# A change to a kernel

A Trainium2 kernel in raw Bass for eight cores. Each change is traced through the code before it is run; then its result is given, and at the end why.

## The inputs

From the reference program:

~~~python
kernel_name = 'mk_adj_preln_d4_adj_r2_ff6ac5'
~~~

The reference program's inputs, by name, type and shape, before any split over the cores:

~~~text
x: float32 [8, 1024, 128]
adj: int32 [1024, 1024]
L0_gnn_Wq: float32 [128, 128]
L0_gnn_bq: float32 [128]
L0_gnn_Wk: float32 [128, 128]
L0_gnn_bk: float32 [128]
L0_gnn_Wv: float32 [128, 128]
L0_gnn_bv: float32 [128]
L0_gnn_Wo: float32 [128, 128]
L0_gnn_bo: float32 [128]
L0_gnn_gamma: float32 [128]
L0_gnn_beta: float32 [128]
L1_gnn_W: float32 [128, 128]
L1_gnn_a: float32 [256, 1]
L2_gnn_W: float32 [128, 128]
L2_gnn_a: float32 [256, 1]
L3_gnn_mlp1_w: float32 [128, 256]
L3_gnn_mlp1_b: float32 [256]
L3_gnn_mlp2_w: float32 [256, 128]
L3_gnn_mlp2_b: float32 [128]
L3_gnn_W_fc: float32 [256, 256]
L3_gnn_a_fc: float32 [512, 1]
L3_gnn_W_hand: float32 [128, 128]
L3_gnn_a_hand: float32 [256, 1]
~~~

## The kernel

This version passes the check below. Parts that the changes do not touch are left out, as marked.

~~~python
import math
from contextlib import ExitStack
import concourse.bass as bass
from concourse import mybir
F32 = mybir.dt.float32
F32R = mybir.dt.float32r
BF16 = mybir.dt.bfloat16
I32 = mybir.dt.int32
ALU = mybir.AluOpType
ACT = mybir.ActivationFunctionType
AX_X = mybir.AxisListType.X
P = 128
N = 1024
F = 128
NT = N // P
PAIRS = NT // 2
PW = 2 * P
HEADS = 4
D = F // HEADS
HALF = 512
HALF_TILES = HALF // P
QC = 4
PIECES = ((0, HALF, 8, 0), (HALF, PW, 4, 8), (HALF + PW, PW, 4, 12))
UNITS = 16
GROUPS = ((0, 4), (4, 4), (8, 4), (12, 2), (14, 2))
LAST = 2
ADJ_RING = 4
PARTS = 4
WARM = 8
# ... lines 30 to 35 stand in the diff
SLOPE = 0.2
STEEP = 1.0 - SLOPE
FAR = 1.0e30
LOWEST = -3.0e38
CLIP = 10.0
LOWEST_WEIGHT = math.exp(-2.0 * CLIP)
SCORE_SCALE = 1.0 / math.sqrt(D)
S1, MINUS_S1, STEEP_S1 = F, F + 1, F + 2
FE = F + 3
def layout(widths):
    at, out = 0, {}
    for name, w in widths:
        out[name] = slice(at, at + w)
        at += w
    return out, at
FIRST, FIRST_W = layout([("wq", F), ("wk", F), ("wv", F), ("bv", F), ("bq", 1), ("bk", 1)])
LATER, LATER_W = layout(
    [("wo", F), ("bo", F), ("gamma", F), ("beta", F)]
    + [(f"{w}{g}", n) for g in range(GATS) for w, n in (("W", FE), ("WT", F), ("a", 2))]
    + [("w1", W2), ("b1", 2), ("wfc", 2 * (W2 + 1)), ("wfcT", 2 * W2), ("afc", 4), ("w2", 2 * F), ("b2", 1)])
class Core:
    def __init__(self, nc, ctx):
        self.nc, self.ctx = nc, ctx
        self.sems = 0
    def sb(self, name, shape, dt=F32, ctx=None):
        return (ctx or self.ctx).enter_context(self.nc.sbuf_tensor(name, shape, dt))
    def sem(self, name):
        self.sems += 1
        return self.nc.alloc_semaphore(name)
class Norm:
    def __init__(self, c, tag, x, y, x_ready, ctx=None, by_act=0):
        self.x, self.y, self.x_ready = x, y, x_ready
        self.stats = c.sb(f"{tag}_stats", [P, NT, 6], F32, ctx)
        self.mv = c.sb(f"{tag}_mean_var", [P, NT, 2], F32, ctx)
        self.var_eps = c.sb(f"{tag}_var_eps", [P, NT], F32, ctx)
        self.rstd = c.sb(f"{tag}_rstd", [P, NT], F32, ctx)
        self.stats_made = c.sem(f"{tag}_stats_made")
        self.mv_made = c.sem(f"{tag}_mv_made")
        self.eps_added = c.sem(f"{tag}_eps_added")
        self.rstd_made = c.sem(f"{tag}_rstd_made")
        self.y_made = c.sem(f"{tag}_y_made")
        self.by_act = by_act
        if by_act:
# ... lines 79 to 105 left out
    def vector_minus_mr(self, dve, t0, t1):
        dve.wait_ge(self.rstd_made, t1)
        dve.scalar_tensor_tensor(out=self.minus_mr[:, t0:t1], in0=self.mv[:, t0:t1, 0], scalar=-1.0,
                                 in1=self.rstd[:, t0:t1], op0=ALU.mult, op1=ALU.mult).then_inc(self.minus_mr_made, t1 - t0)
    def scalar_relu_scale(self, act, t):
        act.wait_ge(self.minus_mr_made, t + 1)
        act.activation(self.y[:, t, :], self.x[:, t, :], ACT.Relu, bias=self.minus_mr[:, t:t + 1],
                       scale=self.rstd[:, t:t + 1]).then_inc(self.y_relu_made, 1)
    def wait_y(self, eng, tiles):
        if tiles <= self.by_act:
            eng.wait_ge(self.y_relu_made, tiles)
        else:
            eng.wait_ge(self.y_made, tiles - self.by_act)
class Gat:
# ... lines 120 to 158 left out
    def tensor_turn(self, pe, p):
# ... lines 160 to 162 left out
        for q in range(2):
            last = pe.transpose(self.prep(p)[0][:, q * P:(q + 1) * P], self.norm.y[:, 2 * p + q, :], self.w["ident"])
# ... lines 165 to 168 left out
    def tensor_s2(self, pe, p):
        pe.wait_ge(self.hT_made, p + 1)
        if self.shares(p):
            pe.wait_ge(self.H_made, p - self.preps + 1)
        pe.matmul(self.prep(p)[0][:, 0:PW], self.w["s2_wide"][:, self.k, :], self.hT[:, p * PW:(p + 1) * PW], start=True,
                  stop=True).then_inc(self.s2_done, 1)
    def tensor_H(self, pe, p):
        if self.shares(p):
            pe.wait_ge(self.H_made, p - self.preps + 1)
        if self.kind == "hand" and p < self.own:
            pe.wait_ge(self.s2_made, p + 1)
        for q in range(2):
            t = 2 * p + q
            last = pe.matmul(self.prep(p)[1][:, q * FE:(q + 1) * FE], self.hT[:, t * P:(t + 1) * P],
                             self.w["later"][:, LATER[f"W{self.k}"]], start=True, stop=True)
        last.then_inc(self.H_done, 1)
    def tensor_products(self, pe, p):
        self.tensor_s2(pe, p)
        self.tensor_H(pe, p)
    def scalar_s2(self, act, p):
        act.wait_ge(self.s2_done, p + 1)
        act.activation(self.s2row[:, p * PW:(p + 1) * PW], self.prep(p)[0][:, 0:PW], ACT.Copy).then_inc(self.s2_made, 1)
    def scalar_H(self, act, p):
        act.wait_ge(self.H_done, p + 1)
        act.activation(self.H[:, 2 * p:2 * p + 2, :], self.prep(p)[1][:, 0:2 * FE].rearrange("p (t f) -> p t f", t=2),
                       ACT.Copy).then_inc(self.H_made, 1)
    def scalar_products(self, act, p):
        self.scalar_s2(act, p)
        self.scalar_H(act, p)
    def vector_max(self, dve, t):
        if t == 0:
            dve.wait_ge(self.s2_made, PAIRS)
# ... lines 201 to 293 left out
    def scalar(self, act, early, late):
        for t in range(NT + 7):
# ... lines 296 to 304 left out
            late(t)
    def tensor_turned(self, pe, t):
        pe.wait_ge(self.pr_made, t + 1)
        if t == 0:
            pe.wait_ge(self.H_made, PAIRS)
        if t >= 2:
            pe.wait_ge(self.prT_made, t - 1)
        for j in range(NT):
            last = pe.transpose(self.turned(t)[:, j * P:(j + 1) * P], self.m["pr"][:, t % 3, j * P:(j + 1) * P],
                                self.w["ident"])
        last.then_inc(self.turn_done, 1)
    def tensor_warm(self, pe):
        for made in (1, 2):
            pe.wait_ge(self.H_made, PAIRS)
            pe.wait_ge(self.y_max, made)
            for j in range(WARM):
                pe.transpose(self.turned(0)[:, 0:P], self.w["ident"], self.w["ident"])
# ... lines 322 to 329 left out
    def tensor(self, pe, early, late):
        self.tensor_warm(pe)
        for t in range(NT + 7):
# ... lines 333 to 337 left out
            late(t)
# ... lines 339 to 343 left out
class Fc:
# ... lines 345 to 390 left out
    def tensor_turn(self, pe, p):
# ... lines 392 to 394 left out
        for q in range(2):
            last = pe.transpose(self.yT_ps(p)[:, q * P:(q + 1) * P], self.norm.y[:, 2 * p + q, :], self.w["ident"])
# ... lines 397 to 413 left out
    def tensor_H(self, pe, t):
        pe.wait_ge(self.o1_made, 2 * (t // 2) + 2)
        if 1 <= t < 4:
            pe.wait_ge(self.H_made, t)
        wfc = self.w["later"][:, LATER["wfc"]].rearrange("p (c n) -> p c n", c=2)
        for c in range(2):
            last = pe.matmul(self.H_ps(t), self.o1T[:, c, t * P:(t + 1) * P], wfc[:, c, :], start=(c == 0), stop=(c == 1))
        last.then_inc(self.H_done, 1)
    def scalar_H(self, act, t):
        act.wait_ge(self.H_done, t + 1)
        act.activation(self.H[:, t, 0:W2 + 1], self.H_ps(t), ACT.Copy).then_inc(self.H_made, 1)
# ... lines 425 to 453 left out
    def scalar_factors(self, act):
        act.wait_ge(self.mG_made, 2)
        act.wait_ge(self.f1_made, PAIRS)
# ... lines 457 to 514 left out
    def scalar(self, act, hand):
        self.scalar_factors(act)
        for t in range(NT + 4):
# ... lines 518 to 522 left out
            if 0 <= p < PAIRS and t % 2 == 0:
                self.scalar_o2T(act, p)
            p = (t - 5) // 2
            if 0 <= p < PAIRS and t % 2 == 1:
# ... lines 527 to 529 left out
    def tensor_weigh(self, pe, t):
        if t >= 4:
            pe.wait_ge(self.v_made, t - 3)
        for j in range(NT):
            if t % HALF_TILES == 0:
                pe.wait_ge(self.prT_made, t // HALF_TILES * NT + j + 1)
            last = pe.matmul(self.acc(t), self.prT[:, j, t * P:(t + 1) * P], self.H[:, j, 1:W2 + 2], start=(j == 0),
                             stop=(j == NT - 1))
        last.then_inc(self.acc_done, 1)
    def tensor_gT(self, pe, t):
        pe.wait_ge(self.g_made, t + 1)
        if t >= 2:
            pe.wait_ge(self.g2T_made, t - 1)
        for c in range(2):
            last = pe.transpose(self.gT_ps(t)[:, c, :], self.g[:, t % 3, c * P:(c + 1) * P], self.w["ident"])
        last.then_inc(self.gT_done, 1)
    def tensor_mlp2(self, pe, p):
        pe.wait_ge(self.g2T_made, 2 * p + 2)
        if 1 <= p < PAIRS - 1:
            pe.wait_ge(self.o2_made, p)
        w2 = self.w["later"][:, LATER["w2"]].rearrange("p (c n) -> p c n", c=2)
        for c in range(2):
            last = pe.matmul(self.m2_ps(p), w2[:, c, :], self.g2T[:, c, p * PW:(p + 1) * PW], start=(c == 0), stop=(c == 1))
        last.then_inc(self.m2_done, 1)
    def tensor_nat(self, pe, p):
        pe.wait_ge(self.o2T_made, p + 1)
        for q in range(2):
            t = 2 * p + q
            last = pe.transpose(self.m2_ps(p)[:, q * P:(q + 1) * P], self.o2T[:, t * P:(t + 1) * P], self.w["ident"])
        last.then_inc(self.nat_done, 1)
    def tensor(self, pe, hand):
        pe.wait_ge(self.w["ones_made"], 1)
        for t in range(NT + 4):
            if t < NT:
                self.tensor_weigh(pe, t)
            if 0 <= t - 2 < NT:
                self.tensor_gT(pe, t - 2)
            p = (t - 4) // 2
            if 0 <= p < PAIRS and t % 2 == 0:
                self.tensor_mlp2(pe, p)
            p = (t - 5) // 2
            if 0 <= p < PAIRS and t % 2 == 1:
                hand.tensor_s2(pe, p)
                self.tensor_nat(pe, p)
                hand.tensor_H(pe, p)
class Jobs:
    def __init__(self):
        self.pre = [("turn", 0, 0), ("q", 0, 0), ("k", 0, 0), ("v", 0, 0), ("turn", 1, 0)]
# ... lines 578 to 584 stand in the diff
            self.at[u] += [("sumsT", g, 0)]
            self.late[u] += [("rows", g, 0)]
            for i in range(QC):
                if (g, i // 2) != (2, 1):
# ... lines 589 to 600 stand in the diff
    def full(self, job):
        return self.index[job] + 1
    def used(self, job):
        return self.banks[:self.index[job] + 1].count(self.bank(job))
def group_of(u):
    g = max(g for g, (start, _) in enumerate(GROUPS) if start <= u)
    return g, u - GROUPS[g][0]
def part_number(g, i):
    wanted = [(g, i) for g, (_, n) in enumerate(GROUPS) for i in range(n) if (g, i) not in TOTAL_OF]
    return wanted.index((g, i))
TOTAL_OF = {(0, 0): 0, (2, 0): 1, (3, 0): 0}
ADDS = [7, 10, 11]
CONTEXT_OUT = {("R", 2, 3): UNITS - 2, ("R", 3, 0): UNITS - 1, ("O", 1, 0): UNITS}
class Attention:
    def __init__(self, c, tmp, tag, x, x_out, norm, y, ps, w, clip_high, adj, first, nbias):
        sb = lambda name, shape, dt=F32: c.sb(f"{tag}_{name}", shape, dt, tmp)
        self.x, self.x_out, self.norm, self.y = x, x_out, norm, y
        self.psum = ps
        self.scores, self.sums = ps[:, 0:4, :], ps[:, 5, :]
        self.w, self.adj, self.first, self.nbias = w, adj, first, nbias
        flat = clip_high[:].rearrange("p t n -> p (t n)")
        self.high_wide = flat[:, 0:NT * HALF].rearrange("p (c n) -> p c n", n=HALF)
        self.high_narrow = flat[:, NT * HALF:NT * N].rearrange("p (q c n) -> p q c n", q=2, n=PW)
        self.jobs = Jobs()
        self.hot = sb("hot", [P, QC - 1 + D])
        self.hT = sb("hT", [P, N])
        self.hb = sb("hb", [P, NT, F])
        self.xb = sb("xb", [P, NT, F])
        self.qkT = {k: sb(f"{k}T", [P, N]) for k in "qk"}
        self.vn = sb("vn", [P, NT, F])
        self.wt = sb("wt", [P, WT_RING, HEADS, HALF])
        self.ctxu = sb("ctxu", [P, 2, QC, HALF])
        self.sums_sb = sb("sums_sb", [P, HALF])
        self.rec = sb("rec", [P, HALF_TILES, HEADS, QC])
        self.recT = sb("recT", [P, 2, HALF_TILES, P])
        self.recR = sb("recR", [P, 2, HALF], F32R)
        self.select = sb("select", [P, QC, P], F32R)
        self.total = sb("total", [P, 2, HALF])
        self.part = sb("part", [P, PARTS, HALF])
# ... lines 640 to 662 left out
        self.z_norm = Norm(c, f"{tag}_z", self.z, None, self.z_made, tmp)
    def res(self, job):
        return self.psum[:, self.jobs.bank(job), :]
    def wait_used(self, eng, job):
        eng.wait_ge(self.work_used[self.jobs.bank(job)], self.jobs.used(job))
    def tensor_job(self, pe, job):
# ... lines 669 to 674 left out
        if job in CONTEXT_OUT:
            pe.wait_ge(self.ctx_out, CONTEXT_OUT[job])
        if kind == "turn":
            pe.wait_ge(self.norm.y_made, HALF_TILES * (k + 1))
            for t in range(HALF_TILES):
                last = pe.transpose(dst[:, t * P:(t + 1) * P], self.y[:, HALF_TILES * k + t, :], w["ident"])
# ... lines 681 to 683 left out
        elif kind == "v":
            self.wait_used(pe, ("turn", k, 0))
            for t in range(HALF_TILES):
                n = (HALF_TILES * k + t) * P
                last = pe.matmul(dst[:, t * P:(t + 1) * P], self.hT[:, n:n + P], first[:, FIRST["wv"]], start=True,
                                 stop=True)
        elif kind == "setup":
# ... lines 691 to 697 left out
            for c in range(2):
                at = 2 * GATS + 2 * c
                for e in range(2):
                    last = pe.matmul(dst[:, at:at + 2], wT[:, e, c * P:(c + 1) * P], a[:, e, :], start=(e == 0),
                                     stop=(e == 1))
        elif kind == "sumsT":
            pe.wait_ge(self.sums_out, k + 1)
            for t in range(HALF_TILES):
                last = pe.transpose(dst[:, t * P:(t + 1) * P], self.sums_sb[:, t * P:(t + 1) * P], w["ident"])
        elif kind == "R":
            self.wait_used(pe, ("rows", k, 0))
            last = pe.matmul(dst, self.select[:, h, :], self.recR[:, k % 2, :], start=True, stop=True)
        elif kind == "rows":
            pe.wait_ge(self.rec_split, 2 * k + 2)
            for t in range(HALF_TILES):
                last = pe.transpose(dst[:, t * P:(t + 1) * P], self.recT[:, k % 2, t, :], w["ident"])
        else:
            pe.wait_ge(self.added, ADDS[k])
            start, width, _, _ = PIECES[k]
            for t in range(width // P):
                for s in range(HALF // width):
                    at = s * width + t * P
                    last = pe.matmul(dst[:, t * P:(t + 1) * P], self.total[:, k, at:at + P], w["later"][:, LATER["wo"]],
                                     start=(s == 0), stop=((s + 1) * width == HALF))
        last.then_inc(self.work_full, 1)
    def tensor_last_O(self, pe, source):
        if source == 0:
            pe.wait_ge(self.exp_made, 2 * UNITS)
            pe.wait_ge(self.added, ADDS[2])
            rows = self.total[:, 0, :]
        else:
            self.wait_used(pe, ("R", 4, source - 1))
            rows = self.part[:, part_number(4, source - 1) % PARTS, :]
        for t in range(LAST):
            for s in range(2):
                at = s * PW + t * P
                mm = pe.matmul(self.scores[:, t, 0:F], rows[:, at:at + P], self.w["later"][:, LATER["wo"]],
# ... lines 735 to 737 left out
    def context_bank(self, u):
        return self.psum[:, 4 if u < UNITS - 2 else u - (UNITS - 2) + 2, :]
    def chunks(self, u):
        piece = max(p for p, (_, _, _, unit) in enumerate(PIECES) if unit <= u)
        start, width, _, unit = PIECES[piece]
        per = HALF // width
        return start, width, [per * (u - unit) + s for s in range(per)]
    def tensor_scores(self, pe, u):
# ... lines 746 to 751 left out
        elif u == HALF_TILES:
# ... lines 753 to 762 left out
    def tensor_context(self, pe, u):
        _, width, chunks = self.chunks(u)
        g, i = group_of(u)
        pe.wait_ge(self.wt_made, 2 * u + 2)
        if u >= UNITS - 2:
            pe.wait_ge(self.exp_made, 2 * UNITS)
        elif u > 0:
            pe.wait_ge(self.ctx_out, u)
        if u == 0:
            self.wait_used(pe, ("v", 0, 0))
            pe.wait_ge(self.hot_made, 1)
            pe.wait_ge(self.select_made, QC)
        elif u == HALF_TILES:
            self.wait_used(pe, ("v", 1, 0))
        ctx = self.context_bank(u)
        for s, c in enumerate(chunks):
            cols = slice(s * width, (s + 1) * width)
            for h in range(HEADS):
                pe.matmul(ctx[h * D:(h + 1) * D, cols], self.vn[:, c, h * D:(h + 1) * D],
                          self.wt[:, u % WT_RING, h, cols], start=True, stop=True, tile_position=(0, h * D))
        if i == 0 and g > 0:
            pe.wait_ge(self.sums_out, g)
        for h in range(HEADS):
            last = pe.matmul(self.sums[h * D:(h + 1) * D, :], self.hot[:, QC - 1 - i:QC - 1 - i + D],
                             self.wt[:, u % WT_RING, h, :], start=(i == 0), stop=(i == GROUPS[g][1] - 1),
                             tile_position=(0, h * D))
        last.then_inc(self.pv_done, 1)
    def tensor(self, pe):
        pe.wait_ge(self.w["ident_made"], 1)
        for made, count in ((0, 3 * WARM), (HALF_TILES, WARM)):
            if made:
                pe.wait_ge(self.norm.stats_made, made)
            for _ in range(count):
                pe.transpose(self.scores[:, 0, 0:P], self.w["ident"], self.w["ident"])
        for j in self.jobs.pre:
            if j == ("q", 0, 0):
                pe.wait_ge(self.w["first_here"], 16)
            self.tensor_job(pe, j)
        self.tensor_scores(pe, 0)
        for j in self.jobs.front:
            self.tensor_job(pe, j)
        for u in range(UNITS + 1):
            if u + 1 < UNITS:
# ... lines 806 to 811 stand in the diff
                self.tensor_job(pe, j)
        for source in range(3):
            self.tensor_last_O(pe, source)
    def scalar_exp(self, act, u):
        for p in range(2):
            act.wait_ge(self.qk_done, u + 1)
            if u >= WT_RING:
                act.wait_ge(self.pv_done, u - WT_RING + 1)
            act.activation(self.wt[:, u % WT_RING, 2 * p:2 * p + 2, :], self.scores[:, 2 * p:2 * p + 2, :], ACT.Exp,
                           bias=self.w["minus_clip"][:], scale=SCORE_SCALE).then_inc(self.exp_made, 1)
    def scalar_sums(self, act, u):
        g, i = group_of(u)
        if i == GROUPS[g][1] - 1:
            act.wait_ge(self.pv_done, u + 1)
            if g > 0:
                act.wait_ge(self.work_full, self.jobs.full(("sumsT", g - 1, 0)))
            act.activation(self.sums_sb[:], self.sums[:], ACT.Copy).then_inc(self.sums_out, 1)
    def scalar_context(self, act, u):
        g, i = group_of(u)
        act.wait_ge(self.pv_done, u + 1)
        if g >= 2:
            self.wait_used(act, ("R", g - 2, i))
        act.activation(self.ctxu[:, g % 2, i, :], self.context_bank(u), ACT.Copy).then_inc(self.ctx_out, 1)
    def scalar_job(self, act, job):
        kind, k, h = job
        if kind in ("turn", "q", "setup", "rows"):
            act.wait_ge(self.work_full, self.jobs.full(job))
        if kind == "turn":
            act.activation(self.hT[:, k * HALF:(k + 1) * HALF], self.res(job),
                           ACT.Relu).then_inc(self.work_used[self.jobs.bank(job)], 1)
        elif kind == "q":
            act.activation(self.qkT["q"][:, k * HALF:(k + 1) * HALF], self.res(job), ACT.Identity,
                           bias=self.first[:, FIRST["bq"]]).then_inc(self.work_used[self.jobs.bank(job)], 1)
        elif kind == "rows":
            if k >= 2:
                act.wait_ge(self.work_full, self.jobs.full(("R", k - 2, GROUPS[k - 2][1] - 1)))
            act.activation(self.recR[:, k % 2, :], self.res(job),
                           ACT.Copy).then_inc(self.work_used[self.jobs.bank(job)], 1)
        elif kind == "setup":
            act.activation(self.setup[:], self.res(job)[:, 0:2 * GATS + 4],
# ... lines 852 to 856 left out
    def scalar(self, act, next_norm):
# ... lines 858 to 864 left out
        for u in range(UNITS + 1):
# ... lines 866 to 872 left out
            if u < UNITS:
                for j in self.jobs.at[u] + self.jobs.late[u]:
                    self.scalar_job(act, j)
        self.scalar_sums(act, UNITS - 1)
        self.scalar_job(act, ("rows", 3, 0))
        self.scalar_context(act, UNITS - 1)
        self.scalar_job(act, ("rows", 4, 0))
        for t in range(HALF_TILES):
            next_norm.scalar_relu_scale(act, t)
    def vector_edge(self, dve, c):
        dve.wait_ge(self.w["adj_here"][c % ADJ_RING], 16 * (c // ADJ_RING + 1))
        second = self.adj[:, c % ADJ_RING, HALF:N].rearrange("p (q n) -> p q n", q=2)
        for high, adj in ((self.high_wide[:, c, :], self.adj[:, c % ADJ_RING, 0:HALF]), (self.high_narrow[:, :, c, :], second)):
            dve.tensor_scalar(high, adj, 0, LOWEST_WEIGHT, ALU.is_gt, ALU.max).then_inc(self.edge_made, 1)
# ... lines 887 to 898 left out
    def vector_job(self, dve, job):
        kind, k, h = job
        if kind in ("turn", "q", "setup", "rows"):
            return
        res, used = self.res(job), self.work_used[self.jobs.bank(job)]
        tiles = slice(HALF_TILES * k, HALF_TILES * (k + 1))
# ... lines 905 to 910 left out
        rows = res.rearrange("p (t f) -> p t f", f=F)
        if kind == "v":
            dve.tensor_tensor(self.vn[:, tiles, :], rows,
                              self.first[:, FIRST["bv"]].rearrange("p (o f) -> p o f", o=1).broadcast_to([P, HALF_TILES, F]),
                              ALU.add).then_inc(used, 1)
        elif kind == "sumsT":
            n = GROUPS[k][1]
            dve.reciprocal(self.rec[:, :, :, 0:n],
                           res.rearrange("p (t h i) -> p t h i", t=HALF_TILES, h=HEADS)[:, :, :, 0:n]).then_inc(used, 1)
            self.vector_split(dve, k)
        elif kind == "R":
            g, i = k, h
            dve.wait_ge(self.ctx_out, GROUPS[g][0] + i + 1)
            if (g, i) in TOTAL_OF:
                if g == 3:
                    dve.wait_ge(self.work_full, self.jobs.full(("O", 0, 0)))
# ... lines 927 to 933 left out
        else:
            start, width, _, _ = PIECES[k]
            tiles = slice(start // P, (start + width) // P)
            dve.wait_ge(self.hb_made, k + 1)
            dve.tensor_tensor(self.z[:, tiles, :], rows[:, 0:width // P, :], self.hb[:, tiles, :],
# ... lines 939 to 941 left out
    def vector_add(self, dve, g, i):
        if (g, i) in TOTAL_OF:
            return
        n = part_number(g, i)
        self.wait_used(dve, ("R", g, i))
        if n > 0:
            dve.wait_ge(self.added, n)
        total = self.total[:, (0, 0, 1, 0)[g], :]
        dve.tensor_tensor(total, total, self.part[:, n % PARTS, :], ALU.add).then_inc(self.added, 1)
    def vector_split(self, dve, g):
# ... lines 952 to 954 left out
        self.wait_used(dve, ("sumsT", g, 0))
        if g == 0:
            dve.wait_ge(self.rec_cleared, 1)
        if g >= 2:
            dve.wait_ge(self.work_full, self.jobs.full(("rows", g - 2, 0)))
        dve.tensor_copy(high.bitcast(F32R), self.rec[:, :, :, 0:n]).then_inc(self.rec_split, 1)
        dve.wait_ge(self.rec_split, 2 * g + 1)
        dve.tensor_tensor(low, self.rec[:, :, :, 0:n], high, ALU.subtract).then_inc(self.rec_split, 1)
    def vector_hb(self, dve, k):
        tiles = slice(HALF_TILES * k, HALF_TILES * (k + 1))
        dve.wait_ge(self.norm.y_made, HALF_TILES * (k + 1))
        dve.wait_ge(self.w["later_here"], 16)
        bo = self.w["later"][:, LATER["bo"]].rearrange("p (o f) -> p o f", o=1).broadcast_to([P, HALF_TILES, F])
        dve.scalar_tensor_tensor(out=self.hb[:, tiles, :], in0=self.y[:, tiles, :], scalar=0.0, in1=bo, op0=ALU.max,
                                 op1=ALU.add).then_inc(self.hb_made, 1)
    def vector_centre(self, dve, t):
        dve.wait_ge(self.z_norm.mv_made, t + 1)
        dve.scalar_tensor_tensor(out=self.z[:, t, :], in0=self.z[:, t, :], scalar=self.z_norm.mv[:, t, 0:1],
                                 in1=self.w["later"][:, LATER["gamma"]], op0=ALU.subtract,
                                 op1=ALU.mult).then_inc(self.zg_made, 1)
    def vector_x(self, dve, t):
        dve.wait_ge(self.z_norm.rstd_made, t + 1)
        dve.wait_ge(self.xb_made, 1)
        dve.wait_ge(self.zg_made, t + 1)
        dve.scalar_tensor_tensor(out=self.x[:, t, :], in0=self.z[:, t, :], scalar=self.z_norm.rstd[:, t:t + 1],
                                 in1=self.xb[:, t, :], op0=ALU.mult, op1=ALU.add).then_inc(self.x_out, 1)
    def vector(self, dve, next_norm):
        self.norm.vector_statistics(dve, 0, HALF_TILES)
        for t in range(HALF_TILES):
            self.norm.vector_scale(dve, t)
        self.norm.vector_statistics(dve, HALF_TILES, NT)
        for t in range(HALF_TILES, NT):
            self.norm.vector_scale(dve, t)
        dve.wait_ge(self.w["first_here"], 16)
        self.vector_job(dve, ("k", 0, 0))
        self.vector_edge(dve, 0)
        self.vector_job(dve, ("v", 0, 0))
        self.vector_edge(dve, 1)
        for p in range(2):
            self.vector_clip(dve, 0, p)
        for j in self.jobs.front:
            self.vector_job(dve, j)
# ... lines 997 to 1004 stand in the diff
            for kind, g, i in self.jobs.at[u]:
                if kind == "R":
                    self.vector_add(dve, g, i)
# ... lines 1008 to 1015 stand in the diff
                    self.vector_centre(dve, t)
            if u == 15:
                for t in range(HALF_TILES):
                    self.vector_x(dve, t)
                next_norm.vector_statistics(dve, 0, HALF_TILES)
        self.vector_tail(dve, next_norm)
    def vector_tail(self, dve, next_norm):
        z_norm = self.z_norm
        second, third = range(HALF_TILES, HALF_TILES + LAST), range(NT - LAST, NT)
        job = lambda *j: self.vector_job(dve, j)
        self.vector_add(dve, 2, 2)
        job("sumsT", 4, 0)
# ... lines 1028 to 1047 stand in the diff
            self.vector_centre(dve, t)
        next_norm.vector_statistics(dve, second[0], second[-1] + 1)
# ... lines 1050 to 1057 stand in the diff
        pool.memset(w["minus_half"][:], -0.5).then_inc(self.consts_made, 1)
        pool.memset(w["ident_t"][:], 0.0).then_inc(self.consts_made, 1)
        pool.memset(self.hot[:], 0.0).then_inc(self.consts_made, 1)
        pool.memset(w["far"][:], FAR).then_inc(self.consts_made, 1)
        pool.memset(w["minus1"][:], -1.0).then_inc(self.consts_made, 1)
        pool.memset(w["minus_clip"][:], -CLIP).then_inc(self.consts_made, 1)
        pool.wait_ge(self.consts_made, 6)
        pool.affine_select(out=w["ident_t"][:], in_=w["ident_t"][:], compare_op=ALU.not_equal, fill=1.0, base=0,
                           pattern=[[-1, P]], channel_multiplier=1).then_inc(w["ident_made"], 1)
        pool.memset(self.hot[:, QC - 1:QC], 1.0).then_inc(self.hot_made, 1)
        for t in (0, HALF_TILES):
            self.norm.gpsimd_rstd(pool, w["minus_half"], t, t + HALF_TILES)
        pool.memset(self.recT[:].rearrange("p a t n -> p (a t n)"), 0.0).then_inc(self.rec_cleared, 1)
        pool.wait_ge(w["ident_made"], 1)
        heads = w["ident"].rearrange("p (h s i) -> p h s i", h=HEADS, s=2)
        for i in range(QC):
            pool.tensor_tensor(self.select[:, i, :].rearrange("p (h d) -> p h d", h=HEADS),
                               heads[:, :, 0, i:i + 1].broadcast_to([P, HEADS, D]),
                               heads[:, :, 1, i:i + 1].broadcast_to([P, HEADS, D]), ALU.add).then_inc(self.select_made, 1)
        self.gpsimd_setup(pool)
        pool.wait_ge(w["later_here"], 16)
        pool.tensor_tensor(self.xb[:], self.x[:],
                           w["later"][:, LATER["beta"]].rearrange("p (o f) -> p o f", o=1).broadcast_to([P, NT, F]),
                           ALU.add).then_inc(self.xb_made, 1)
        second, third = (HALF_TILES, NT - LAST), (NT - LAST, NT)
        for norm, (t0, t1) in ((self.z_norm, (0, HALF_TILES)), (next_norm, (0, HALF_TILES)), (self.z_norm, second),
                               (self.z_norm, third), (next_norm, second), (next_norm, third)):
            norm.gpsimd_rstd(pool, w["minus_half"], t0, t1)
    def gpsimd_setup(self, pool):
        w = self.w
        self.wait_used(pool, ("setup", 0, 0))
        for g in range(GATS):
            wide = w["later"][:, LATER[f"W{g}"]]
            for col, by in ((S1, 1.0), (MINUS_S1, -1.0), (STEEP_S1, STEEP)):
                pool.tensor_scalar(wide[:, col:col + 1], self.setup[:, 2 * g:2 * g + 1], by, 0.0, ALU.mult,
                                   ALU.add).then_inc(w["setup_spread"], 1)
            pool.tensor_copy(w["s2_wide"][:, g, :], self.setup[:, 2 * g + 1:2 * g + 2].broadcast_to([P, P])
                             ).then_inc(w["setup_spread"], 1)
        wfc = w["later"][:, LATER["wfc"]].rearrange("p (c n) -> p c n", c=2)
        for c in range(2):
            at = 2 * GATS + 2 * c
            pool.tensor_copy(w["f1_wide"][:, c, :], self.setup[:, at:at + 1].broadcast_to([P, P])
                             ).then_inc(w["setup_spread"], 1)
            pool.tensor_copy(wfc[:, c, 0:1], self.setup[:, at + 1:at + 2]).then_inc(w["setup_spread"], 1)
    SETUP_STEPS = 4 * GATS + 4
def program(nc, x_in, adj_in, adjT_in, first_in, later_in, out):
    with ExitStack() as ctx:
        c = Core(nc, ctx)
        x = c.sb("x", [P, NT, F])
        y = c.sb("y", [P, NT, F])
        later = c.sb("later", [P, LATER_W])
        ident = c.sb("ident", [P, P])
        clip_high = c.sb("clip_high", [P, NT, N])
        nbias = c.sb("nbias", [P, NT, N], BF16)
        bounds = c.sb("bounds", [P, 2])
        w = {"later": later, "ident_t": ident, "ident": ident[:], "s2_wide": c.sb("s2_wide", [P, GATS, P]),
             "f1_wide": c.sb("f1_wide", [P, 2, P]), "minus1": c.sb("minus1", [P, 1]), "far": bounds[:, 0:1],
             "minus_clip": bounds[:, 1:2],
             "minus_half": c.sb("minus_half", [P, NT])}
        w |= {"first_here": c.sem("first_here"), "later_here": c.sem("later_here"), "nbias_made": c.sem("nbias_made"),
              "ident_made": c.sem("ident_made"), "ones_made": c.sem("ones_made"),
              "setup_spread": c.sem("setup_spread")}
        adj_here = w["adj_here"] = [c.sem(f"adj_here{t}") for t in range(ADJ_RING)]
        stored = c.sem("stored")
        x_here = [c.sem("x_here0"), c.sem("x_here1")]
        x1, x2, x3, x4 = (c.sem(f"x{k}_ready") for k in (1, 2, 3, 4))
# ... lines 1124 to 1130 stand in the diff
        shared = {}
        def gat_ps(*preps, last=None):
            own = PAIRS if last is None else PAIRS - 1
            prep = lambda p: [psum[:, bank, :] for bank in (last if p >= own else preps[p % len(preps)])]
            return turned, lambda t: psum[:, 4 + t % 2, 0:F], prep, len(preps), own
        gat1 = Gat(c, "gat1", 0, "elu", x, x1, x2, norm1, gat_ps((4, 5), (2, 3)), w, nbias, shared)
        with ExitStack() as tmp:
            first = c.sb("first", [P, FIRST_W], F32, tmp)
            adj = c.sb("adj", [P, ADJ_RING, N], I32, tmp)
            att = Attention(c, tmp, "att", x, x1, norm0, y,
                            psum, w, clip_high, adj, first, nbias)
        gat2 = Gat(c, "gat2", 1, "plain", x, x2, x3, norm2, gat_ps((6, 7), last=(0, 1)), w, nbias, shared)
        two = lambda ap: ap.rearrange("p (c n) -> p c n", c=2)
        fc_row = lambda p: psum[:, (6, 6, 0, 3)[p], 0:PW]
        fc_ps = (fc_row, fc_row, lambda p: two(psum[:, (6, 6, 0, 3)[p], :]),
                 lambda t: psum[:, (7, 7, 7, 7, 1, 2, 4, 5)[t], 0:W2 + 1],
                 lambda t: psum[:, t % 4, 0:W2 + 1], lambda t: two(psum[:, 4 + t % 2, 0:PW]),
                 lambda p: psum[:, (6, 6, 6, 0)[p], 0:PW])
        fc = Fc(c, "fc", x3, norm3, fc_ps, w, clip_high, (None, None, None, None))
        hand = Gat(c, "hand", 2, "hand", x, x3, x4, None, gat_ps((7, 7), last=(1, 2)), w, nbias, shared, fc.o2T, fc.o2T_made)
        for name, n in (("y", 2), ("t", 2), ("pr", 3), ("prT", 2)):
            shared[name] = c.sb(f"gat_{name}", [P, n, N])
        for name in ("ev", "rv", "part"):
            shared[name] = c.sb(f"gat_{name}", [P, NT, F])
        fc.v, fc.ev, fc.g = (c.sb(f"fc_{n}", [P, 3, W2]) for n in ("v", "ev", "g"))
        fc.g2T = c.sb("fc_g2T", [P, 2, N])
        block = ctx.enter_context(nc.Block())
        rows = lambda dram: dram[0].rearrange("(t p) f -> p t f", p=P)
        @block.sync
        def _(sp):
            def load_adj(dram, t):
                sp.dma_start(adj[:, t % ADJ_RING, :], dram[t * P:(t + 1) * P, :]).then_inc(adj_here[t % ADJ_RING], 16)
            for k in range(2):
                tiles = slice(HALF_TILES * k, HALF_TILES * (k + 1))
                sp.dma_start(x[:, tiles, :], rows(x_in)[:, tiles, :]).then_inc(x_here[k], 16)
            sp.dma_start(first[:], first_in).then_inc(w["first_here"], 16)
            for k in range(2):
                sp.wait_ge(x_here[k], 16)
                sp.sem_inc(x_loaded, HALF_TILES)
# ... lines 1170 to 1182 left out
            for p in range(PAIRS):
                sp.wait_ge(x4, 2 * p + 2)
                sp.dma_start(rows(out)[:, 2 * p:2 * p + 2, :], x[:, 2 * p:2 * p + 2, :]).then_inc(stored, 16)
            sp.wait_ge(stored, 16 * PAIRS)
        @block.gpsimd
        def _(pool):
            att.gpsimd(pool, norm1)
            pool.wait_ge(x1, NT)
# ... lines 1191 to 1199 left out
        def _(dve):
            def norm_behind(norm):
                def before(i):
                    if 0 <= i - 1 < NT:
                        norm.vector_stats(dve, i - 1)
                def after(i):
                    if 0 <= i - 1 < NT:
                        norm.vector_mean(dve, i - 1)
                    if 0 <= i - 2 < NT:
                        norm.vector_scale(dve, i - 2)
                    if 0 <= i - 1 < NT:
                        norm.vector_eps(dve, i - 1, i)
                return before, after
            att.vector(dve, norm1)
            gat1.vector(dve, *norm_behind(norm2))
            gat2.vector(dve, *norm_behind(norm3))
            fc.vector(dve)
            hand.vector(dve, lambda i: None, lambda i: None)
        def pair_at(t, lag):
            p = (t - lag) // 2
            return p if 0 <= p < PAIRS and (t - lag) % 2 == 0 else None
        @block.scalar
        def _(act):
            def gat_early(nxt):
                def early(t):
                    if (p := pair_at(t, 7)) is not None:
                        nxt.scalar_products(act, p)
                    if (p := pair_at(t, 6)) is not None:
                        nxt.scalar_hT(act, p)
                return early
            def fc_early(t):
                if t == 6:
                    fc.scalar_hT(act, 0)
                if t == 7:
                    fc.scalar_o1(act, 0)
            def fc_late(t):
                if t == 8:
                    fc.scalar_H(act, 0)
                    fc.scalar_f1(act, 0)
                    fc.scalar_H(act, 1)
            att.scalar(act, norm1)
# ... lines 1241 to 1253 stand in the diff
            fc.scalar_hT(act, 2)
            fc.scalar_o1(act, 1)
            for p in range(1, PAIRS):
                if p + 2 < PAIRS:
                    fc.scalar_hT(act, p + 2)
                if p + 1 < PAIRS:
                    fc.scalar_o1(act, p + 1)
                for t in (2 * p, 2 * p + 1):
                    fc.scalar_H(act, t)
                fc.scalar_f1(act, p)
            fc.scalar(act, hand)
            hand.scalar(act, lambda t: None, lambda t: None)
        @block.tensor
        def _(pe):
            def gat_early(nxt):
                def early(t):
                    if (p := pair_at(t, 6)) is not None:
                        nxt.tensor_turn(pe, p)
                return early
            def gat_late(nxt):
                def late(t):
                    if (p := pair_at(t, 6)) is not None:
                        nxt.tensor_products(pe, p)
                return late
            def fc_early(t):
                if t == 6:
                    fc.tensor_turn(pe, 0)
                if t == 7:
                    fc.tensor_o1(pe, 0)
            def fc_late(t):
                if t == 8:
                    fc.tensor_H(pe, 0)
                    fc.tensor_f1(pe, 0)
                    fc.tensor_H(pe, 1)
            att.tensor(pe)
            pe.wait_ge(att.ctx_out, UNITS)
            pe.wait_ge(att.sums_out, len(GROUPS))
            att.wait_used(pe, ("O", 1, 0))
            pe.wait_ge(w["setup_spread"], Attention.SETUP_STEPS)
            for p in range(2):
                gat1.tensor_turn(pe, p)
                gat1.tensor_s2(pe, p)
            for p in range(2):
# ... lines 1297 to 1303 stand in the diff
            fc.tensor_turn(pe, 2)
            fc.tensor_o1(pe, 1)
            for p in range(1, PAIRS):
                if p + 2 < PAIRS:
                    fc.tensor_turn(pe, p + 2)
                if p + 1 < PAIRS:
                    fc.tensor_o1(pe, p + 1)
                for t in (2 * p, 2 * p + 1):
                    fc.tensor_H(pe, t)
                fc.tensor_f1(pe, p)
            fc.tensor(pe, hand)
            hand.tensor(pe, lambda t: None, lambda t: None)
def kernel(**inputs):
    import numpy as np
    import concourse.bacc as bacc
    from concourse.bass_utils import run_bass_kernel_spmd
    arr = {n: np.asarray(a) for n, a in inputs.items()}
    xs, adj = arr["x"], np.ascontiguousarray(arr["adj"])
    cores = xs.shape[0]
    def cols(v):
        return v.reshape(-1, P).T
    def rows(v):
        return np.broadcast_to(v.reshape(1, -1), (P, v.size))
    def side_by_side(parts, where, width):
        block = np.zeros((P, width), np.float32)
        for name, a in parts.items():
            at = where[name]
            block[:, at.start:at.start + a.shape[1]] = a
        return block
    L0 = lambda n: arr["L0_gnn_" + n]
    L3 = lambda n: arr["L3_gnn_" + n]
    first = side_by_side({"wq": L0("Wq").T, "wk": L0("Wk").T, "wv": L0("Wv").T, "bv": rows(L0("bv")), "bq": cols(L0("bq")),
                          "bk": cols(L0("bk"))}, FIRST, FIRST_W)
    parts = {"wo": L0("Wo").T, "bo": rows(L0("bo")), "gamma": rows(L0("gamma")),
             "beta": rows(L0("beta"))}
    for g, (W, a) in enumerate(((arr["L1_gnn_W"], arr["L1_gnn_a"]), (arr["L2_gnn_W"], arr["L2_gnn_a"]),
                                (L3("W_hand"), L3("a_hand")))):
        parts |= {f"W{g}": W, f"WT{g}": W.T, f"a{g}": cols(a)}
    by_rows = lambda a: a.reshape(2, P, -1).transpose(1, 0, 2)
# ... lines 1343 to 1357 left out
~~~

## The check

Each version is built for the chip and then run in the instruction-level simulator with its race detector on. The run must end, and the outputs must be finite and agree with the reference within bounds. A version can fail by a data race, a semaphore race, a deadlock, NaN or inf, wrong values, a read of memory that it has not written, or a refusal by the build. The simulator fills memory that was never written with NaN and refuses most reads of bytes that still belong to an earlier tile. The race detector takes semaphore waits and drains, with what follows from them, as order. Queue order serves between TensorE's matmuls and transposes, except in the row-tile case below; on another engine it does not order a compute instruction's write after an earlier compute instruction's read, whatever the distance. It also counts as data races, when nothing orders them, two engines on one PSUM bank and 32-partition quadrant, reads included; two matmuls from different row tiles of one tiling mode into one bank and quadrant; and two Pool instructions in which different Q7 cores both read or both write the same 16 partitions, the cores being counted from each operand's start partition. A wait on an engine's compute instruction covers its earlier compute instructions. Most reads of SBUF or PSUM bytes last written under another tensor's name are refused, padding included.

## Change 1, to the kernel above

~~~diff
--- before.py
+++ after.py
@@ -30,6 +30,7 @@
 AHEAD = 2
 WT_RING = 3
 NBIAS_AT = 6
+EDGES_AT = {0: (2,), 1: (3, 4), 2: (5,), 3: (6,), 4: (7,)}
 W2 = 2 * F
 GATS = 3
 LN_EPS = 1e-5
@@ -578,7 +579,7 @@
         self.front = [("k", 1, 0), ("v", 1, 0)]
         self.at = [[] for _ in range(UNITS + 1)]
         self.late = [[] for _ in range(UNITS + 1)]
-        self.at[1] += [("q", 1, 0)]
+        self.at[0] += [("q", 1, 0)]
         self.at[2] += [("setup", 0, 0)]
         for g in range(3):
             u = QC * (g + 1) + 1
@@ -589,12 +590,12 @@
                     self.at[u + 1 + i // 2] += [("R", g, i)]
         self.late[12] += [("O", 0, 0)]
         self.late[15] += [("sumsT", 3, 0), ("R", 2, 2)]
-        self.late[16] += [("rows", 3, 0), ("sumsT", 4, 0), ("R", 2, 3), ("R", 3, 0), ("rows", 4, 0), ("R", 3, 1), ("O", 1, 0),
-                          ("R", 4, 0), ("R", 4, 1)]
+        self.late[16] += [("rows", 3, 0), ("sumsT", 4, 0), ("R", 2, 3), ("R", 3, 0), ("rows", 4, 0), ("R", 3, 1),
+                          ("R", 4, 0), ("R", 4, 1), ("O", 1, 0)]
         order = self.pre + self.front + [j for u in range(UNITS + 1) for j in self.at[u] + self.late[u]]
         self.index = {j: i for i, j in enumerate(order)}
         first = [6, 0, 1, 4]
-        last = [6, 7, 6, 7, 4, 2, 7, 6, 3, 4, 2]
+        last = [6, 7, 6, 7, 4, 2, 7, 6, 4, 2, 3]
         self.banks = first + [6 + i % 2 for i in range(len(order) - len(first) - len(last))] + last
     def bank(self, job):
         return self.banks[self.index[job]]
@@ -806,6 +807,10 @@
                 self.tensor_scores(pe, u + 1)
             for j in self.jobs.at[u]:
                 self.tensor_job(pe, j)
+            if u == 0:
+                self.wait_used(pe, ("v", 0, 0))
+                for _ in range(WARM):
+                    pe.transpose(self.context_bank(0)[:, 0:P], self.w["ident"], self.w["ident"])
             if u > 0:
                 self.tensor_context(pe, u - 1)
             for j in self.jobs.late[u]:
@@ -997,8 +1002,8 @@
         for u in range(UNITS + 1):
             for j in self.jobs.at[u]:
                 self.vector_job(dve, j)
-            if AHEAD + u < NT:
-                self.vector_edge(dve, AHEAD + u)
+            for c in EDGES_AT.get(u, ()):
+                self.vector_edge(dve, c)
             if u + 1 < UNITS:
                 for p in range(2):
                     self.vector_clip(dve, u + 1, p)
@@ -1008,8 +1013,8 @@
             if u < UNITS:
                 for j in self.jobs.late[u]:
                     self.vector_job(dve, j)
-            if u in (5, 6):
-                self.vector_hb(dve, u - 5)
+            if u in (2, 3):
+                self.vector_hb(dve, u - 2)
             if u == 13:
                 self.z_norm.vector_statistics(dve, 0, HALF_TILES)
                 for t in range(HALF_TILES):
@@ -1028,20 +1033,20 @@
         job("R", 2, 3)
         next_norm.vector_minus_mr(dve, 0, HALF_TILES)
         job("R", 3, 0)
+        job("R", 3, 1)
+        job("R", 4, 0)
+        self.vector_add(dve, 3, 1)
+        job("R", 4, 1)
         self.vector_add(dve, 2, 3)
-        job("R", 3, 1)
-        self.vector_add(dve, 3, 1)
-        job("R", 4, 0)
-        job("R", 4, 1)
         job("O", 1, 0)
         z_norm.vector_statistics(dve, second[0], second[-1] + 1)
+        for t in second:
+            self.vector_centre(dve, t)
         for t in third:
             dve.wait_ge(self.O_done, t - third[0] + 1)
             dve.tensor_tensor(self.z[:, t, :], self.scores[:, t - third[0], 0:F], self.hb[:, t, :],
                               ALU.add).then_inc(self.z_made, 1)
         z_norm.vector_statistics(dve, third[0], NT)
-        for t in second:
-            self.vector_centre(dve, t)
         for t in second:
             self.vector_x(dve, t)
         for t in third:
@@ -1050,8 +1055,7 @@
         for t in third:
             self.vector_x(dve, t)
         next_norm.vector_statistics(dve, third[0], NT)
-        next_norm.vector_minus_mr(dve, second[0], second[-1] + 1)
-        for t in third:
+        for t in range(HALF_TILES, NT):
             next_norm.vector_scale(dve, t)
     def gpsimd(self, pool, next_norm):
         w = self.w
@@ -1124,7 +1128,7 @@
         x_loaded = c.sem("x_loaded")
         psum = ctx.enter_context(nc.psum_tensor("psum", [P, 8, HALF], F32))
         norm0 = Norm(c, "ln0", x, y, x_loaded)
-        norm1 = Norm(c, "ln1", x, y, x1, by_act=NT - LAST)
+        norm1 = Norm(c, "ln1", x, y, x1, by_act=HALF_TILES)
         norm2 = Norm(c, "ln2", x, y, x2)
         norm3 = Norm(c, "ln3", x, y, x3)
         turned = lambda t: psum[:, 2 * (t % 2):2 * (t % 2) + 2, :].rearrange("p a n -> p (a n)")
@@ -1241,13 +1245,14 @@
             for p in range(2):
                 gat1.scalar_hT(act, p)
                 gat1.scalar_s2(act, p)
-            for t in range(HALF_TILES, NT - LAST):
-                norm1.scalar_relu_scale(act, t)
             for p in range(2):
                 gat1.scalar_H(act, p)
             for p in range(2, PAIRS):
                 gat1.scalar_hT(act, p)
-                gat1.scalar_products(act, p)
+            for p in range(2, PAIRS):
+                gat1.scalar_s2(act, p)
+            for p in range(2, PAIRS):
+                gat1.scalar_H(act, p)
             gat1.scalar(act, gat_early(gat2), lambda t: None)
             gat2.scalar(act, fc_early, fc_late)
             fc.scalar_hT(act, 1)
@@ -1297,7 +1302,10 @@
                 gat1.tensor_H(pe, p)
             for p in range(2, PAIRS):
                 gat1.tensor_turn(pe, p)
-                gat1.tensor_products(pe, p)
+            for p in range(2, PAIRS):
+                gat1.tensor_s2(pe, p)
+            for p in range(2, PAIRS):
+                gat1.tensor_H(pe, p)
             gat1.tensor(pe, gat_early(gat2), gat_late(gat2))
             gat2.tensor(pe, fc_early, fc_late)
             fc.tensor_turn(pe, 1)
~~~

### Trace

Step 1. Hunks in order.
- `EDGES_AT` is new: edge tiles 2 to 7 run at u=0 to 4 (adj ring, `clip_high`, `edge_made`).
- Job q(1) moves from `at[1]` to `at[0]`.
- `late[16]` moves O(1) behind R(4,0) and R(4,1), and `last` ends 4, 2, 3.
- `tensor` adds WARM transposes into bank 4 at u=0.
- `vector` takes edges from `EDGES_AT`. `vector_hb` moves to u=2, 3.
- `vector_tail` reorders R(3,1), R(4,0), R(4,1) and the adds (3,1) and (2,3), with centre(second) earlier (`added`, `part`, `total`).
- The tail scales tiles 4 to 7 on DVE, and `by_act` becomes 4.
- gat1's scalar and tensor preparation are split into turn, s2 and H loops (banks 2 to 5).

Step 2. Job order. `at[1]` was otherwise empty and lay directly after `at[0]`, so q(1) keeps index 7. Indices are turn0 0, q0 1, k0 2, v0 3, turn1 4, k1 5, v1 6, q1 7. With `first = [6, 0, 1, 4]`, turn1 gets bank 6, k1 bank 7, v1 bank 6 and q1 bank 7. PE, scalar and vector all iterate `at[0]`. k1 on bank 7 is read by DVE in `front`, before its loop. The opening lines of `tensor_job` are left out. No printed line makes q(1) depend on something issued later.

Step 3. Tail banks. `late[15]` plus `late[16]` holds 11 jobs against 11 entries: sumsT3 6, R22 7, rows3 6, sumsT4 7, R23 4, R30 2, rows4 7, R31 6, R40 4, R41 2, O1 3. O(1) had bank 3 before and still does. `CONTEXT_OUT` requires `ctx_out` of 16 for it, which covers unit 15's context in bank 3. The assignment is consistent.

Step 4. Do the warm transposes collide with a reader in bank 4? v(0) is in bank 4 and DVE reads it in the v job. `self.wait_used(pe, ("v", 0, 0))` stands before the loop, so that read is over. The next writer is context 0 at u=1, on TensorE, with full row extent (`tile_position=(0, h * D)`) and `start=True`. By the Trainium skill's PSUM page `first_mm` clears the bits and overwrites, so the identity data do not survive. The identity was waited for at the start of `tensor`. DVE issues v(0) before any wait that needs PE's u=0 work, so this wait makes no cycle.

Step 5. Edges. u=0 gives tile 2; u=1 gives 3, 4; u=2 gives 5; u=3 gives 6; u=4 gives 7. Order is still ascending, so `edge_made` counts mean the same. Tile 4 uses slot 0 and waits for 32 on `adj_here[0]`; its predecessor tile 0 was consumed before the loop. The clips of unit u+1 find their edge earlier or at the same time. The sync queue's load lines are left out.

Step 6. Can `vector_hb` at u=2 block for ever on `later_here`? By the end of u=2 edges through 5 are issued. In the earlier order PE had to run job setup at u=2, which reads the later weights. DVE could then pass edge 5 at u=3 and would stop at the clip of unit 4. So the later load already had to arrive with edges through 5 done. That is the same condition. `y_made` of 4 and 8 comes from scales issued before the loop, and hb only reads `y`.

Step 7. Tail adds. `part_number` counts pairs not in `TOTAL_OF = {(0, 0): 0, (2, 0): 1, (3, 0): 0}`. The list is (0,1)=0, (0,2)=1, (0,3)=2, (1,0)=3, (1,1)=4, (1,2)=5, (1,3)=6, (2,1)=7, (2,2)=8, (2,3)=9, (3,1)=10, (4,0)=11, (4,1)=12.
`vector_add` does `if n > 0: dve.wait_ge(self.added, n)` and then `.then_inc(self.added, 1)`.

Step 8. Running DVE's adds by hand. The main loop adds only R jobs in `at[u]`: groups 0 and 1 give 7 adds, and (2,1) at u=14 gives the eighth. R(2,2) is in `late[15]`, so its add is the tail's first, `self.vector_add(dve, 2, 2)`, which waits for 8 and brings `added` to 9. Then come sumsT4, R(2,3), R(3,0), R(3,1), R(4,0) and `self.vector_add(dve, 3, 1)`. Its n is 10, so it waits for `added >= 10` while `added` is 9. The tenth increment is from `self.vector_add(dve, 2, 3)`, two calls later on the same DVE queue, behind job R(4,1).

Step 9. Could something else raise `added`? The body of the R job (lines 927 to 933) is left out. The constants speak against it: `ADDS = [7, 10, 11]` equals exactly the adds of groups 0 and 1, plus three for group 2, plus (3,1). Were the three `TOTAL_OF` jobs counted as well, O(1)'s wait for 10 would be met before `total[1]` had (2,3), and an add's wait for n would no longer cover its predecessor. In the old order (2,3) with n=9 preceded (3,1) with n=10, and each wait was met exactly.

Step 10. Consequence on the other queues. PE reaches O(1) and waits for `ADDS[1]`, 10, also never met. `tensor_last_O` and gat1's first turn stay behind it. Scalar goes on into the relu scales and gat1 and then starves. DVE stays blocked in front of R(4,1), and nothing breaks the cycle.

Step 11. Remaining places. With `by_act=HALF_TILES`, scalar does tiles 0 to 3 and DVE tiles 4 to 7, and `wait_y` subtracts 4 accordingly; the removed `minus_mr` call served only scalar tiles 4 and 5. In gat1, H(2) and H(3) still follow their own s2 on PE, and scalar keeps the same order: hT(2), hT(3), s2(2), s2(3), H(2), H(3). PE waits `H_made` of 1 and 2 for pairs 2 and 3, met by scalar's H(0) and H(1) issued earlier. Moving centre(second) ahead puts it behind its own `mv_made` waits. All this lies past the stall.

Step 12. Forecast. The reordered add (3,1) waits on a count that only a later instruction of its own queue can supply, on every schedule. The earlier changes (warm transposes, edges, hb) show no fault before it in the printed lines. The run should stop in a deadlock in the attention tail. The only reservation is the unseen R body, against which the `ADDS` values speak.

Verdict before the run: it deadlocks (chance of passing: 3 in 100).

### Result

The version deadlocked.

~~~text
DeadlockException: Deadlock detected!
simulate(): machine quiescent with 34 timeline(s) still parked — deadlock:
  core 0 I-143: parked on SemWait { wait: SyncWait { sync_type: semaphore, id: 186, ant_name: Some("att_z_eps_added"), wait_mode: sem_ge_imm, wait_value: Some(6), wait_reg: None }, receive_overhead_ns: 8 }
  core 0 I-1485: parked on SemWait { wait: SyncWait { sync_type: semaphore, id: 154, ant_name: Some("gat1_yT_done"), wait_mode: sem_ge_imm, wait_value: Some(1), wait_reg: None }, receive_overhead_ns: 8 }
  core 0 I-2401: parked on SemWait { wait: SyncWait { sync_type: semaphore, id: 171, ant_name: Some("att_added"), wait_mode: sem_ge_imm, wait_value: Some(10), wait_reg: None }, receive_overhead_ns: 29 }
[cut]
~~~

## Trying a fix

Step 8 found this fault. The printed wait for `att_added` of 10 fits both DVE's add (3,1) and PE's O(1), likely PE's. Pool lacks `att_z_eps_added` 6 and scalar lacks `gat1_yT_done` 1 downstream. Swapping the two adds restores ascending n.

~~~diff
--- before.py
+++ after.py
@@ -1036,7 +1036,7 @@
         job("R", 3, 1)
         job("R", 4, 0)
+        self.vector_add(dve, 2, 3)
+        job("R", 4, 1)
         self.vector_add(dve, 3, 1)
-        job("R", 4, 1)
-        self.vector_add(dve, 2, 3)
         job("O", 1, 0)
         z_norm.vector_statistics(dve, second[0], second[-1] + 1)
~~~

Add (2,3) waits for 9, which (2,2) supplied, and (3,1) then waits for 10; O(1) gets 10 and the last projection 11. R(4,1) refills `part` slot 0, last read by (2,2), so its likely wait is for 9 and is met. The scales of tiles 4 to 7, the early centre and the split gat1 loops run for the first time; their printed counts agree, but left-out lines could hide a second fault. Chance of passing: 88 in 100.

The patched version passed the check.

The pass confirms that rising part order ends the stall, and that the change's other hunks pass together with the swap; no run tested any of them alone. The patched version was not run on a chip. The patch cures the fault and adds no wait. Of the change's new order it gives up the place of add (3,1) ahead of job R(4,1) and that of add (2,3) behind it. R(3,1) and R(4,0) stay ahead of both adds. The wait before R(4,1)'s write of `part` was a guess at left-out lines.

## Why change 1 failed

`vector_add` waits `dve.wait_ge(self.added, n)` for its own part number and then adds one to `added`, so the adds must be issued in rising part order. That rule comes from the code. The kernel before the change kept it by issuing (2,3) before (3,1).

A chip would hang too (not run): the code makes the wait unsatisfiable, and the Trainium skill's page on debugging hangs lists an unsatisfiable set of semaphore waits as a cause.

The trace in hindsight. The forecast was right, by the right cause. Step 8 decided it, and step 7's part numbers recount correctly. Step 9 rested on the left-out R body. The deadlock itself settles that doubt: had the `TOTAL_OF` jobs also raised `added`, the wait for 10 would have been met. Steps 2, 5 and 6 leaned on the unprinted opening of `tensor_job`, the adjacency loads and the setup wait. The pass of the patched version, which keeps those changes, settles these doubts for the check.

To carry over. When calls are reordered on one queue and each waits for a count taken from its own number, list the numbers in the new issue order and compare each wait with the increments already issued ahead of it.
